# Reloading the shared wo0/f2 weight tiles from the sync engine's DMA queue instead of the GpSimd queue

A Trainium2 kernel in raw Bass, reviewed for correctness before it was run.

## The reference

~~~python
import numpy as np
import jax
import jax.numpy as jnp
def _softmax(x, axis=-1):
    return jax.nn.softmax(x, axis=axis)
def _gelu(x):
    return jax.nn.gelu(x, approximate=True)
def _silu(x):
    return jax.nn.silu(x)
def _sigmoid(x):
    return jax.nn.sigmoid(x)
def _layernorm(x, axis=-1, eps=1e-05):
    m = jnp.mean(x, axis=axis, keepdims=True)
    v = jnp.var(x, axis=axis, keepdims=True)
    return (x - m) / jnp.sqrt(v + eps)
def _scatter_add(tgt, idx, src, axis=0):
    return tgt.at[idx].add(src)
def _segment_sum(src, seg, n):
    return jax.ops.segment_sum(src, seg, n)
kernel_name = 'mk_xattn_seq_d2_seqx_r4_fa158f'
def setup_inputs(seed: int=0):
    np.random.seed(seed)
    _w = jnp.asarray
    def _rec_inputs():
        import jax
        import jax.numpy as jnp
        _rk = jax.random.key(seed)
        x = -0.0002928 + 1 * jax.random.normal(jax.random.fold_in(_rk, 1), (64, 256, 256), jnp.float32)
        _lenS = 256 - jax.random.randint(jax.random.fold_in(_rk, 7), (64,), 0, max(1, 256 // 4) + 1, jnp.int32)
        _lenS2 = 77 - jax.random.randint(jax.random.fold_in(_rk, 8), (64,), 0, max(1, 77 // 4) + 1, jnp.int32)
        _ctx_1024P = jax.random.normal(jax.random.fold_in(_rk, 11), (64, 16, 256), jnp.float32)
        _ctx_1024c = jax.random.dirichlet(jax.random.fold_in(_rk, 511), 0.3 * jnp.ones((16,), jnp.float32), (64, 77))
        _ctx_1024t = jnp.einsum('bsk,bkd->bsd', _ctx_1024c, _ctx_1024P)
        _ctx_1024t = _ctx_1024t * jax.lax.rsqrt(jnp.mean(jnp.square(_ctx_1024t)) + 1e-12) * 0.953939
        ctx_1024 = -1.39393e-06 + 0.999914 * (_ctx_1024t + 0.3 * jax.random.normal(jax.random.fold_in(_rk, 611), (64, 77, 256), jnp.float32))
        return (x, ctx_1024)
    x, ctx_1024 = _rec_inputs()
    def _L0_xattn_setup():
        import jax, jax.numpy as jnp
        import numpy as np
        B, Q, KV = (2, 512, 512)
        D_MODEL = 256
        N_HEADS = 16
        D_KV = 64
        EPS = 1e-06
        key = jax.random.key(seed)
        ks = jax.random.split(key, 7)
        s = 0.02
        return {'hidden_states': jax.random.normal(ks[0], (B, Q, D_MODEL), jnp.float32), 'key_value_states': jax.random.normal(ks[1], (B, KV, D_MODEL), jnp.float32), 'wq': jax.random.normal(ks[2], (D_MODEL, N_HEADS * D_KV), jnp.float32) * s, 'wk': jax.random.normal(ks[3], (D_MODEL, N_HEADS * D_KV), jnp.float32) * s, 'wv': jax.random.normal(ks[4], (D_MODEL, N_HEADS * D_KV), jnp.float32) * s, 'wo': jax.random.normal(ks[5], (N_HEADS * D_KV, D_MODEL), jnp.float32) * s, 'norm_w': jnp.ones((D_MODEL,), jnp.float32)}
    _L0_xattn_all = _L0_xattn_setup()
    _L0_xattn_in = {k: v for k, v in _L0_xattn_all.items() if k in ('wq', 'wk', 'wv', 'wo', 'norm_w')}
    del _L0_xattn_all
    def _L1_xattn_setup():
        import jax, jax.numpy as jnp
        import numpy as np
        B, T, SE, C, H = (2, 512, 512, 256, 16)
        HS = C // H
        EPS = 1e-05
        def _ln(x, g, b):
            mu = jnp.mean(x, axis=-1, keepdims=True)
            var = jnp.mean(jnp.square(x - mu), axis=-1, keepdims=True)
            return (x - mu) * jax.lax.rsqrt(var + EPS) * g + b
        def _mha(q_in, kv_in, wq, bq, wk, bk, wv, bv, causal):
            q = jnp.einsum('btc,hcd->bhtd', q_in, wq) + bq[None, :, None, :]
            k = jnp.einsum('bsc,hcd->bhsd', kv_in, wk) + bk[None, :, None, :]
            v = jnp.einsum('bsc,hcd->bhsd', kv_in, wv) + bv[None, :, None, :]
            scores = jnp.einsum('bhtd,bhsd->bhts', q, k) * q.shape[-1] ** (-0.5)
            if causal:
                t, s = (scores.shape[-2], scores.shape[-1])
                mask = jnp.tril(jnp.ones((t, s), bool))
                scores = jnp.where(mask, scores, -jnp.inf)
            p = jax.nn.softmax(scores, axis=-1)
            o = jnp.einsum('bhts,bhsd->bhtd', p, v)
            b_, h_, t_, d_ = o.shape
            return o.transpose(0, 2, 1, 3).reshape(b_, t_, h_ * d_)
        key = jax.random.key(seed)
        ks = iter(jax.random.split(key, 40))
        nrm = lambda shape, s=0.02: jax.random.normal(next(ks), shape, jnp.float32) * s
        inp = {'x_e': jax.random.normal(next(ks), (B, SE, C), jnp.float32), 'x': jax.random.normal(next(ks), (B, T, C), jnp.float32), 'mq_w': nrm((H, C, HS)), 'mq_b': nrm((H, HS)), 'mk_w': nrm((H, C, HS)), 'mk_b': nrm((H, HS)), 'mv_w': nrm((H, C, HS)), 'mv_b': nrm((H, HS)), 'm_proj_w': nrm((C, C)), 'm_proj_b': nrm((C,)), 'cq_w': nrm((H, C, HS)), 'cq_b': nrm((H, HS)), 'ck_w': nrm((H, C, HS)), 'ck_b': nrm((H, HS)), 'cv_w': nrm((H, C, HS)), 'cv_b': nrm((H, HS)), 'c_proj_w': nrm((C, C)), 'c_proj_b': nrm((C,)), 'f_w1': nrm((C, 4 * C)), 'f_b1': nrm((4 * C,)), 'f_w2': nrm((4 * C, C)), 'f_b2': nrm((C,)), 'ln1_g': jnp.ones((C,), jnp.float32), 'ln1_b': jnp.zeros((C,), jnp.float32), 'ln2_g': jnp.ones((C,), jnp.float32), 'ln2_b': jnp.zeros((C,), jnp.float32), 'ln3_g': jnp.ones((C,), jnp.float32), 'ln3_b': jnp.zeros((C,), jnp.float32)}
        return inp
    _L1_xattn_all = _L1_xattn_setup()
    _L1_xattn_in = {k: v for k, v in _L1_xattn_all.items() if k in ('mq_w', 'mq_b', 'mk_w', 'mk_b', 'mv_w', 'mv_b', 'm_proj_w', 'm_proj_b', 'cq_w', 'cq_b', 'ck_w', 'ck_b', 'cv_w', 'cv_b', 'c_proj_w', 'c_proj_b', 'f_w1', 'f_b1', 'f_w2', 'f_b2', 'ln1_g', 'ln1_b', 'ln2_g', 'ln2_b', 'ln3_g', 'ln3_b')}
    del _L1_xattn_all
    return {'x': x, 'ctx_1024': ctx_1024, 'L0_xattn_wq': _L0_xattn_in['wq'], 'L0_xattn_wk': _L0_xattn_in['wk'], 'L0_xattn_wv': _L0_xattn_in['wv'], 'L0_xattn_wo': _L0_xattn_in['wo'], 'L0_xattn_norm_w': _L0_xattn_in['norm_w'], 'L1_xattn_mq_w': _L1_xattn_in['mq_w'], 'L1_xattn_mq_b': _L1_xattn_in['mq_b'], 'L1_xattn_mk_w': _L1_xattn_in['mk_w'], 'L1_xattn_mk_b': _L1_xattn_in['mk_b'], 'L1_xattn_mv_w': _L1_xattn_in['mv_w'], 'L1_xattn_mv_b': _L1_xattn_in['mv_b'], 'L1_xattn_m_proj_w': _L1_xattn_in['m_proj_w'], 'L1_xattn_m_proj_b': _L1_xattn_in['m_proj_b'], 'L1_xattn_cq_w': _L1_xattn_in['cq_w'], 'L1_xattn_cq_b': _L1_xattn_in['cq_b'], 'L1_xattn_ck_w': _L1_xattn_in['ck_w'], 'L1_xattn_ck_b': _L1_xattn_in['ck_b'], 'L1_xattn_cv_w': _L1_xattn_in['cv_w'], 'L1_xattn_cv_b': _L1_xattn_in['cv_b'], 'L1_xattn_c_proj_w': _L1_xattn_in['c_proj_w'], 'L1_xattn_c_proj_b': _L1_xattn_in['c_proj_b'], 'L1_xattn_f_w1': _L1_xattn_in['f_w1'], 'L1_xattn_f_b1': _L1_xattn_in['f_b1'], 'L1_xattn_f_w2': _L1_xattn_in['f_w2'], 'L1_xattn_f_b2': _L1_xattn_in['f_b2'], 'L1_xattn_ln1_g': _L1_xattn_in['ln1_g'], 'L1_xattn_ln1_b': _L1_xattn_in['ln1_b'], 'L1_xattn_ln2_g': _L1_xattn_in['ln2_g'], 'L1_xattn_ln2_b': _L1_xattn_in['ln2_b'], 'L1_xattn_ln3_g': _L1_xattn_in['ln3_g'], 'L1_xattn_ln3_b': _L1_xattn_in['ln3_b']}
def reference(x, ctx_1024, L0_xattn_wq, L0_xattn_wk, L0_xattn_wv, L0_xattn_wo, L0_xattn_norm_w, L1_xattn_mq_w, L1_xattn_mq_b, L1_xattn_mk_w, L1_xattn_mk_b, L1_xattn_mv_w, L1_xattn_mv_b, L1_xattn_m_proj_w, L1_xattn_m_proj_b, L1_xattn_cq_w, L1_xattn_cq_b, L1_xattn_ck_w, L1_xattn_ck_b, L1_xattn_cv_w, L1_xattn_cv_b, L1_xattn_c_proj_w, L1_xattn_c_proj_b, L1_xattn_f_w1, L1_xattn_f_b1, L1_xattn_f_w2, L1_xattn_f_b2, L1_xattn_ln1_g, L1_xattn_ln1_b, L1_xattn_ln2_g, L1_xattn_ln2_b, L1_xattn_ln3_g, L1_xattn_ln3_b):
    import jax
    import jax.numpy as jnp
    def _L0_xattn_ref(hidden_states, key_value_states, wq, wk, wv, wo, norm_w):
        import jax, jax.numpy as jnp
        import numpy as np
        B, Q, KV = (2, 512, 512)
        D_MODEL = 256
        N_HEADS = 16
        D_KV = 64
        EPS = 1e-06
        var = jnp.mean(jnp.square(hidden_states), axis=-1, keepdims=True)
        normed = hidden_states * jax.lax.rsqrt(var + EPS) * norm_w
        b, q_len, _ = hidden_states.shape
        kv_len = key_value_states.shape[1]
        def split_heads(x):
            return x.reshape(b, -1, N_HEADS, D_KV).transpose(0, 2, 1, 3)
        q = split_heads(normed @ wq)
        k = split_heads(key_value_states @ wk)
        v = split_heads(key_value_states @ wv)
        scores = jnp.einsum('bhqd,bhkd->bhqk', q, k)
        attn = jax.nn.softmax(scores.astype(jnp.float32), axis=-1).astype(scores.dtype)
        ctx = jnp.einsum('bhqk,bhkd->bhqd', attn, v)
        ctx = ctx.transpose(0, 2, 1, 3).reshape(b, q_len, N_HEADS * D_KV)
        attn_out = ctx @ wo
        return hidden_states + attn_out
    def _L1_xattn_ref(x_e, x, mq_w, mq_b, mk_w, mk_b, mv_w, mv_b, m_proj_w, m_proj_b, cq_w, cq_b, ck_w, ck_b, cv_w, cv_b, c_proj_w, c_proj_b, f_w1, f_b1, f_w2, f_b2, ln1_g, ln1_b, ln2_g, ln2_b, ln3_g, ln3_b):
        import jax, jax.numpy as jnp
        import numpy as np
        B, T, SE, C, H = (2, 512, 512, 256, 16)
        HS = C // H
        EPS = 1e-05
        def _ln(x, g, b):
            mu = jnp.mean(x, axis=-1, keepdims=True)
            var = jnp.mean(jnp.square(x - mu), axis=-1, keepdims=True)
            return (x - mu) * jax.lax.rsqrt(var + EPS) * g + b
        def _mha(q_in, kv_in, wq, bq, wk, bk, wv, bv, causal):
            q = jnp.einsum('btc,hcd->bhtd', q_in, wq) + bq[None, :, None, :]
            k = jnp.einsum('bsc,hcd->bhsd', kv_in, wk) + bk[None, :, None, :]
            v = jnp.einsum('bsc,hcd->bhsd', kv_in, wv) + bv[None, :, None, :]
            scores = jnp.einsum('bhtd,bhsd->bhts', q, k) * q.shape[-1] ** (-0.5)
            if causal:
                t, s = (scores.shape[-2], scores.shape[-1])
                mask = jnp.tril(jnp.ones((t, s), bool))
                scores = jnp.where(mask, scores, -jnp.inf)
            p = jax.nn.softmax(scores, axis=-1)
            o = jnp.einsum('bhts,bhsd->bhtd', p, v)
            b_, h_, t_, d_ = o.shape
            return o.transpose(0, 2, 1, 3).reshape(b_, t_, h_ * d_)
        h = _mha(_ln(x, ln1_g, ln1_b), _ln(x, ln1_g, ln1_b), mq_w, mq_b, mk_w, mk_b, mv_w, mv_b, causal=True)
        x = x + h @ m_proj_w + m_proj_b
        h = _mha(_ln(x, ln2_g, ln2_b), x_e, cq_w, cq_b, ck_w, ck_b, cv_w, cv_b, causal=False)
        x = x + h @ c_proj_w + c_proj_b
        h = jax.nn.relu(_ln(x, ln3_g, ln3_b) @ f_w1 + f_b1) @ f_w2 + f_b2
        return x + h
    x = _L0_xattn_ref(x, ctx_1024, L0_xattn_wq, L0_xattn_wk, L0_xattn_wv, L0_xattn_wo, L0_xattn_norm_w)
    x = _L1_xattn_ref(ctx_1024, x, L1_xattn_mq_w, L1_xattn_mq_b, L1_xattn_mk_w, L1_xattn_mk_b, L1_xattn_mv_w, L1_xattn_mv_b, L1_xattn_m_proj_w, L1_xattn_m_proj_b, L1_xattn_cq_w, L1_xattn_cq_b, L1_xattn_ck_w, L1_xattn_ck_b, L1_xattn_cv_w, L1_xattn_cv_b, L1_xattn_c_proj_w, L1_xattn_c_proj_b, L1_xattn_f_w1, L1_xattn_f_b1, L1_xattn_f_w2, L1_xattn_f_b2, L1_xattn_ln1_g, L1_xattn_ln1_b, L1_xattn_ln2_g, L1_xattn_ln2_b, L1_xattn_ln3_g, L1_xattn_ln3_b)
    return x
_drawn_inputs = setup_inputs
def setup_inputs(seed=0):
    import zlib
    import numpy as np
    out = dict(_drawn_inputs(seed))
    spreads = {'L0_xattn_norm_w': (1.0, 0.6),
     'L1_xattn_ln1_g': (1.0, 0.6),
     'L1_xattn_ln1_b': (0.0, 0.771),
     'L1_xattn_ln2_g': (1.0, 0.6),
     'L1_xattn_ln2_b': (0.0, 0.8),
     'L1_xattn_ln3_g': (1.0, 0.6),
     'L1_xattn_ln3_b': (0.0, 0.574)}
    factors = {'L1_xattn_mq_w': 8.0,
     'L1_xattn_mq_b': 29.982,
     'L1_xattn_mk_w': 8.0,
     'L1_xattn_mk_b': 64.0,
     'L1_xattn_mv_b': 8.0,
     'L1_xattn_m_proj_b': 2.783,
     'L1_xattn_cq_w': 8.0,
     'L1_xattn_cq_b': 51.959,
     'L1_xattn_ck_w': 8.0,
     'L1_xattn_ck_b': 64.0,
     'L1_xattn_cv_b': 8.0,
     'L1_xattn_c_proj_b': 3.078,
     'L1_xattn_f_b1': 6.392,
     'L1_xattn_f_b2': 2.946}
    for name, (base, spread) in spreads.items():
        noise = np.random.default_rng([zlib.crc32(name.encode()), seed]).standard_normal(out[name].shape)
        drawn = base * np.exp(spread * noise) if base else spread * noise
        out[name] = jnp.asarray(drawn.astype(out[name].dtype))
    for name, factor in factors.items():
        out[name] = (out[name] * factor).astype(out[name].dtype)
    return out
~~~

## The kernel before

This version passed the check below.

Parts that the change does not touch are left out, as marked.

~~~python
from contextlib import ExitStack
import concourse.bass as bass
from concourse import mybir
ALU = mybir.AluOpType
ACT = mybir.ActivationFunctionType
AX_X = mybir.AxisListType.X
AX_XY = mybir.AxisListType.XY
F32 = mybir.dt.float32
F32R = mybir.dt.float32r
BF16 = mybir.dt.bfloat16
P = 128
EPS_RMS = 1e-6
EPS_LN = 1e-5
MASKED = -1e30
RINGS = {"bank": 8, "split": 1, "chain": 1, "max": 1, "masked": 1, "summed": 1}
FIRST = 24
USES = {
    "stat": {"chain": 2}, "rms": {"chain": 3}, "norm": {}, "turn": {"bank": 1, "split": 1},
    "q0": {"bank": 1}, "k0": {"bank": 1}, "v0": {"bank": 1}, "ctx": {"bank": 1, "split": 1},
    "qs0": {"bank": 1, "max": 1, "summed": 1, "chain": 1}, "ln": {"chain": 2}, "mt": {"bank": 1},
    "tr0": {"bank": 1}, "pv0": {"bank": 1, "split": 1}, "wo": {"bank": 1},
    "ck": {"bank": 1}, "cv": {"bank": 1}, "q1": {"bank": 1}, "k1": {"bank": 1}, "v1": {"bank": 1},
# ... lines 23 to 27 left out
LOOP_ORDER_TEXT = """
# ... lines 29 to 37 left out
ACT_ORDER_TEXT = """
# ... lines 39 to 45 left out
DVE_ORDER_TEXT = """
# ... lines 47 to 74 left out
LOOP_ORDER, STAGES, BANKS = steps(LOOP_ORDER_TEXT)
ACT_ORDER, DVE_ORDER = parts_of(ACT_ORDER_TEXT), parts_of(DVE_ORDER_TEXT)
# ... lines 77 to 113 left out
SUMMED = {1: ("qsA", "qsB"), 2: ("qs2",)}
CARRIED_SUMS = [step for step in LOOP_ORDER for k in SUMMED
                if step[0] in SUMMED[k] and (STAGES[step] + 1) % 3 < (STAGES["ln", k] + 1) % 3]
CARRIED = [(p, step) for step in LOOP_ORDER for p in sources(step) if (STAGES[p] + 1) % 3 < (STAGES[step] + 1) % 3]
def signals(order):
    inside = set(order)
    given = {r: [] for r in RINGS}
# ... lines 121 to 143 left out
    return given
def slot_uses(order):
    uses = {r: [0] * n for r, n in RINGS.items()}
    for r, given in signals(order).items():
# ... lines 148 to 150 left out
class Counts:
    def __init__(self, order, before, per_turn, turn, past=None, settle=False, after=()):
        self.past, self.settle = past, settle
        self.after = after
        self.of = {step: {"place": k, **{r: [None] * n for r, n in USES[step[0]].items()}} for k, step in enumerate(order)}
        self.seen = set()
        for ring, given in signals(order).items():
            at = [0] * RINGS[ring]
            for step, j, s in given:
                at[s] += 1
                value, total = before[ring][s] + at[s], sum(before[ring]) + sum(at)
                if per_turn is not None:
                    value = turn * per_turn[ring][s] + value
                    total = turn * sum(per_turn[ring]) + total
                self.of[step][ring][j] = (s, value, total)
    def next(self, step):
        self.seen.add(step)
        return self.of[step]
    def source(self, step, reader):
        if STAGES[step] == STAGES[reader]:
            return self.of.get(step)
        return self.past.of.get(step) if self.past else None
def wait(eng, sem, value):
    if not (isinstance(value, int) and value < 1):
        eng.wait_ge(sem, value)
def decoder(nc, x, ctx, w, out):
    NB, T, C = x.shape
    S = ctx.shape[1]
    H = 16
    KT = C // P
    TT = T // P
    D0 = w["wq0"].shape[1] // H
    D1 = C // H
    M0 = H * D0 // P
    MF = w["f1"].shape[1] // P
    assert (T, C, S, D0, D1) == (256, 256, 77, 64, 16)
    def part(*stages):
        return [step for step in LOOP_ORDER if stage_of(step) in stages]
    parts = [(part(2), 1, (None, None, 0)), (part(0, 2), 1, (0, None, 1)), (LOOP_ORDER, NB - 3, None),
             (LOOP_ORDER, 1, (NB - 2, NB - 3, NB - 1)),
             (part(0, 1), 1, (NB - 1, NB - 2, None)), (part(1), 1, (None, NB - 1, None))]
    before = {r: [FIRST if r == "bank" else 0] * n for r, n in RINGS.items()}
    turns = []
    for order, count, batch in parts:
        uses = slot_uses(order)
        turns.append((order, before, uses, count, batch))
        before = {r: [a + count * b for a, b in zip(before[r], uses[r])] for r in RINGS}
    with ExitStack() as stack:
        def sb(name, shape, dt=F32):
            return stack.enter_context(nc.sbuf_tensor(name, shape, dt))
        def sem(name):
            return stack.enter_context(nc.semaphore(name))
        ps = stack.enter_context(nc.psum_tensor("ps", [P, 8, 512], F32))
        split_names = ("wq0", "wv0", "mq", "mk", "mv", "mp", "cq", "cv", "cp", "f1")
        wh, wl = {}, {}
        for n in split_names:
            rows, cols = w[n].shape
            wh[n] = sb("hi_" + n, [P, rows // P, cols], F32R)
            wl[n] = sb("lo_" + n, [P, rows // P, cols], F32R)
        wk0 = sb("wk0", [P, KT, H * D0])
        tail_h, tail_l = sb("tail_h", [P, M0, C], F32R), sb("tail_l", [P, M0, C], F32R)
        for n in ("wo0", "f2"):
            wh[n], wl[n] = tail_h, tail_l
        parted = {n: nc.dram_tensor("parted_" + n, [2, P, M0, C], F32, kind="Internal").ap() for n in ("wo0", "f2")}
        wck = sb("wck", [P, KT, C])
        ident = sb("ident", [P, P])
        causal, causalT = sb("causal", [P, P], BF16), sb("causalT", [P, P], BF16)
        small = sb("small", [P, 20])
        parity, minus_half, msq = small[:, 0:2], small[:, 2:4], small[:, 4:6]
        veps, rstd = (small[:, a:a + 6].rearrange("p (s t) -> p s t", t=TT) for a in (6, 12))
        passed = sb("passed", [P, TT])
        bias_h, minus_bias = sb("bias_h", [P, MF]), sb("minus_bias", [P, MF])
        qbias = sb("qbias", [P, 2, KT])
        kbias = sb("kbias", [P, 2, KT, 2])
        row = sb("row", [P, 3, C])
        head_of32 = sb("head_of32", [P, H], F32R)
        xin = sb("xin", [P, TT, C])
        cin = sb("cin", [P, C])
        stats = sb("stats", [P, 3, TT, 6])
        mv = sb("mv", [P, 3, TT, 2])
        xTh, xTl = sb("xTh", [P, KT, T], F32R), sb("xTl", [P, KT, T], F32R)
        cT = sb("cT", [P, KT, S])
        cTh, cTl = sb("cTh", [P, KT, S], F32R), sb("cTl", [P, KT, S], F32R)
        q0T = sb("q0T", [P, M0, T])
        k0bd = sb("k0bd", [P, M0, 2, S])
        v0 = sb("v0", [P, H * D0])
        coTh, coTl = sb("coTh", [P, M0, T], F32R), sb("coTl", [P, M0, T], F32R)
        kcbd = sb("kcbd", [P, KT, 2, S])
        vc = sb("vc", [P, H // 2, 3 * D1])
        x1 = sb("x1", [P, TT, C])
        xr = sb("xr", [P, TT, C])
        xs = sb("xs", [P, TT, C])
        z = sb("z", [P, TT, C])
        zTh, zTl = sb("zTh", [P, KT, T], F32R), sb("zTl", [P, KT, T], F32R)
        z1 = sb("z1", [P, TT, C])
        z1Th, z1Tl = sb("z1Th", [P, KT, T], F32R), sb("z1Tl", [P, KT, T], F32R)
        q1T = sb("q1T", [P, KT, T])
        k1bd = sb("k1bd", [P, KT, 2, T])
        v1 = sb("v1", [P, TT, H // 2, 3 * D1])
        y = xr
        negmax = [sb(f"negmax{i}", [P, TT, H]) for i in range(2)]
        sums = [sb(f"sums{i}", [P, TT, H]) for i in range(2)]
        logs = sb("logs", [P, TT, H])
        mparts = sb("mparts", [P, TT, 4, 2, H], F32R)
        maxT = sb("maxT", [P, T], F32R)
        over = sb("over", [P, TT, H])
        rows0 = sb("rows0", [P, 2, 4 * S])
        probs0 = sb("probs0", [P, 4, 512])
        probs1 = sb("probs1", [P, 8, 512])
        hTh, hTl = coTh, coTl
        gain = probs0[:, 0, 0:4 * KT].rearrange("p (g k) -> p g k", k=KT)
        shift = probs0[:, 1, 0:3 * KT].rearrange("p (g k) -> p g k", k=KT)
        bias = probs0[:, 2, 0:6 * KT].rearrange("p (g k) -> p g k", k=KT)
        stage_w = [probs1[:, 4 * i:4 * i + 4, :].rearrange("p a b -> p (a b)") for i in range(2)]
        full = [sem(f"full{i}") for i in range(RINGS["bank"])]
        free = [sem(f"free{i}") for i in range(RINGS["bank"])]
        maxed, masked = sem("maxed"), sem("masked")
# ... lines 268 to 277 left out
        y_ready, y_stored = sem("y_ready"), sem("y_stored")
        parts_out, summed_up = sem("parts_out"), sem("summed_up")
        tail_in = {"wo": sem("wo_in"), "f2": sem("f2_in")}
        w_in = [sem("w_in0"), sem("w_in1")]
# ... lines 282 to 289 left out
        WEIGHTS = [("wq0", 0, None), ("wv0", None, None), ("f1", 3, 2),
                   ("mq", 1, 0), ("mk", 1, 0), ("mv", 1, 0), ("cq", 2, 1), ("cv", None, None),
                   ("mp", None, None), ("cp", None, None), ("wo0", None, None), ("f2", None, None)]
        BIAS = {"mq": 0, "mk": 1, "mv": 2, "cq": 3}
# ... lines 294 to 298 left out
        def orders(eng, run):
            past = None
            for k, (order, before, uses, count, batch) in enumerate(turns):
# ... lines 302 to 305 left out
                else:
                    with eng.Fori(0, NB - 3) as i:
                        earlier = {r: [a - b for a, b in zip(before[r], uses[r])] for r in RINGS}
                        run(order, Counts(order, before, uses, i, Counts(order, earlier, uses, i), False, order),
                            (i + 1, i, i + 2))
                    last = {r: [a + (count - 1) * b for a, b in zip(before[r], uses[r])] for r in RINGS}
                    past = Counts(order, last, None, 0)
        def probs_slot(step, r):
            n = step[0]
            if n == "tr0":
                return probs0[:, 2 * r + step[2] % 2, :]
            return probs1[:, (4 if n == "skB" or n == "sk2" and step[1] == 0 else 0) + r, :]
        def rows_of_four(t, g):
            if t == 0:
                return rows0[:, g % 2, :]
            return q0T[:, 2 * g:2 * g + 2, :].rearrange("p a q -> p (a q)")[:, 0:4 * S]
        def norm_place(k, b, t):
            return (2, b * 2 + t + 1) if k == 1 else (1, b * 4 + 2 * k - 4 + t + 1)
        def split_tile(step):
            if step[0] == "ctx":
                return cTh[:], cTl[:], KT, S
            if step == ("turn", 0):
                return xTh[:], xTl[:], KT, T
            if step[0] == "pv0":
                return coTh[:, 2 * step[1]:2 * step[1] + 2, :], coTl[:, 2 * step[1]:2 * step[1] + 2, :], 2, T
            if step[0] == "pv":
                return zTh[:, step[2]:step[2] + 1, :], zTl[:, step[2]:step[2] + 1, :], 1, T
            ts = slice(step[2] * P, step[2] * P + P)
            if step[1] == 1:
                return z1Th[:, :, ts], z1Tl[:, :, ts], KT, P
            return zTh[:, :, ts], zTl[:, :, ts], KT, P
        block = stack.enter_context(nc.Block())
        @block.sync
        def _(sp):
            small = [(gain, "gains"), (shift, "shifts"), (bias, "biases"), (bias_h[:], "f1b"), (wk0[:], "wk0"),
                     (wck[:], "ck")]
            for tile, n in small:
                src = w[n]
                if n in ("wk0", "ck"):
                    src = src.rearrange("(k p) n -> p k n", p=P)
                sp.dma_start(tile, src).then_inc(consts_in, 16)
            sp.dma_start(row[:, :, :], w["rows"].unsqueeze(0).to_broadcast([P, 3, C])).then_inc(consts_in, 16)
            for i, (n, _g, _s) in enumerate(WEIGHTS):
                if i >= 2:
                    sp.wait_ge(w_free[i % 2], i // 2)
                    sp.wait_ge(w_bias, i - 1)
                sp.dma_start(staged(i), w[n].rearrange("(k p) n -> p k n", p=P)).then_inc(w_in[i % 2], 16)
            sp.dma_start(xin[:], x_v[0]).then_inc(x_in, 16)
            sp.dma_start(x1[:], x_v[0]).then_inc(xres_in, 16)
            sp.dma_start(cin[0:S, :], ctx[0]).then_inc(c_in, 16)
            def store_parts(n, value):
                i = [m for m, _, _ in WEIGHTS].index(n)
                sp.wait_ge(w_free[i % 2], i // 2 + 1)
                sp.dma_start(parted[n][0], tail_h[:].bitcast(F32)).then_inc(parts_out, 16)
                sp.dma_start(parted[n][1], tail_l[:].bitcast(F32)).then_inc(parts_out, 16)
                sp.wait_ge(parts_out, value)
            store_parts("wo0", 32)
            store_parts("f2", 64)
            def run(order, c, batch):
                for step in order:
                    b, u, n = batch[stage_of(step)], c.next(step), step[0]
                    more = not isinstance(b, int) or b + 1 < NB
                    if step == ("turn", 0) and more:
                        sp.wait_ge(x_used, b + 1)
                        sp.dma_start(xin[:], x_at(x_v, b + 1)).then_inc(x_in, 16)
                    elif n == "ctx" and more:
                        sp.wait_ge(c_used, b + 1)
                        sp.dma_start(cin[0:S, :], context_at(b + 1)).then_inc(c_in, 16)
                    elif n == "proj" and step[1] == 1 and ("proj", 1, 1 - step[2]) in c.seen and more:
                        sp.wait_ge(x1_used, b + 1)
                        sp.dma_start(x1[:], x_at(x_v, b + 1)).then_inc(xres_in, 16)
                    elif n == "f2" and (n, 1 - step[1]) in c.seen:
                        sp.wait_ge(y_ready, b * 2 + 2)
                        sp.dma_start(x_at(out_v, b), y[:]).then_inc(y_stored, 16)
            def x_at(tensor, b):
                if isinstance(b, int):
                    return tensor[b]
                return tensor[bass.ds(b, 1)].rearrange("a p t c -> (a p) t c")
            def context_at(b):
                return ctx[b] if isinstance(b, int) else ctx[bass.ds(b, 1)].rearrange("a s c -> (a s) c")
            orders(sp, run)
            sp.wait_ge(y_stored, 16 * NB + 16)
        @block.gpsimd
        def _(pool):
            nc.gpsimd.memset(ident[:], 0.0).then_inc(consts_made, 1)
            nc.gpsimd.memset(causal[:], 0.0).then_inc(consts_made, 1)
            nc.gpsimd.memset(causalT[:], 0.0).then_inc(consts_made, 1)
            nc.gpsimd.memset(minus_half[:], -0.5).then_inc(consts_made, 1)
            nc.gpsimd.memset(vc[:], 0.0).then_inc(consts_made, 1)
            nc.gpsimd.memset(v1[:], 0.0).then_inc(consts_made, 1)
            nc.gpsimd.memset(k0bd[:], 0.0).then_inc(consts_made, 1)
            pool.wait_ge(consts_made, 7)
            nc.gpsimd.affine_select(out=ident[:], in_=ident[:], compare_op=ALU.not_equal, fill=1.0, base=0,
                                    pattern=[[-1, P]], channel_multiplier=1).then_inc(consts_made, 1)
            nc.gpsimd.affine_select(out=causal[:], in_=causal[:], compare_op=ALU.is_ge, fill=MASKED, base=0,
                                    pattern=[[-1, P]], channel_multiplier=1).then_inc(consts_made, 1)
            nc.gpsimd.affine_select(out=causalT[:], in_=causalT[:], compare_op=ALU.is_ge, fill=MASKED, base=0,
                                    pattern=[[1, P]], channel_multiplier=-1).then_inc(consts_made, 1)
            def inverse_root(stage, ready, ts):
                pool.wait_ge(stat_ready[stage], ready)
                nc.gpsimd.tensor_tensor(rstd[:, stage, ts], veps[:, stage, ts], minus_half[:, ts],
                                        ALU.pow).then_inc(rstd_ready[stage], 1)
            def load_parts(kind):
                n = "wo0" if kind == "wo" else "f2"
                nc.gpsimd.dma_start(tail_h[:], parted[n][0]).then_inc(tail_in[kind], 16)
                nc.gpsimd.dma_start(tail_l[:], parted[n][1]).then_inc(tail_in[kind], 16)
            pool.wait_ge(parts_out, 64)
            load_parts("wo")
            def run(order, c, batch):
                for step in order:
                    b, u, n = batch[stage_of(step)], c.next(step), step[0]
                    if n == "rms":
                        inverse_root(0, b + 1, slice(0, TT))
                    elif n == "stat":
                        k, t = step[1:]
                        inverse_root(*norm_place(k, b, t), slice(t, t + 1))
                    elif n == "norm" and step[1] > 1:
                        k, t = step[1:]
                        if k == 2 and t == 0:
                            pool.wait_ge(y_stored, b * 16 + 16)
                        pool.wait_ge(stat_ready[1], norm_place(k, b, t)[1])
                        nc.gpsimd.tensor_tensor(xr[:, t, :], xs[:, t, :], row[:, k - 1, :], ALU.add).then_inc(xr_ready, 1)
                        if step == ("norm", 2, 1) and ("wo", 0) in order:
                            load_parts("wo")
                    elif n == "norm" and step[1] == 1:
                        t = step[2]
                        pool.wait_ge(norm_ready[2], b * 2 + t + 1)
                        nc.gpsimd.tensor_tensor(x1[:, t, :], x1[:, t, :], row[:, 0, :], ALU.add).then_inc(x1_ready, 1)
                    if n in ("wo", "f2") and (n, 1 - step[1]) in c.seen:
                        done = {s: v for st in order if st[0] == n for s, v, _ in c.of[st]["bank"]}
                        for s, v in done.items():
                            pool.wait_ge(full[s], v)
                        later = [st[0] for st in (order if n == "wo" else ()) if st[0] == "f2"]
                        later += [st[0] for st in c.after if st[0] in ("wo", "f2")]
                        nc.gpsimd.tensor_tensor(passed[:], minus_half[:], minus_half[:], ALU.mult)
                        if later and not (later[0] == "wo" and ("norm", 2, 1) in c.after):
                            load_parts(later[0])
            orders(pool, run)
        @block.scalar
        def _(act):
            def copy(o, i):
                return nc.scalar.copy(o, i)
            def landed(u, j=0):
                s, v, _ = u["bank"][j]
                act.wait_ge(full[s], v)
                return s
            def value_columns(dst, src, s):
                for e in range(2):
                    ins = copy(dst[:, :, 2 * D1 * e:2 * D1 * e + D1],
                               src.rearrange("p (g e d) -> p e g d", e=2, d=D1)[:, e])
                ins.then_inc(free[s], 1)
            def exponential_sums(u, j, w, heads, width, signal=None):
                (s, _, _), (_, _, total) = u["bank"][j], u["max"][j]
                act.wait_ge(maxed, total)
                for i, (t, h) in enumerate(heads):
                    scores = bank(s)[:, i * width:(i + 1) * width]
                    ins = nc.scalar.activation(scores, scores, ACT.Exp, bias=negmax[w][:, t, h:h + 1],
                                               accum_out=sums[w][:, t, h:h + 1])
                ins.then_inc(signal or free[s], 1)
            def summed(c, reader):
                taken = [c.source(st, reader) for st in LOOP_ORDER if st[0] in SUMMED[reader[1]]]
                last = {}
                for of in taken:
                    for s, v, _ in of["bank"] if of else ():
                        last[s] = v
                for s, v in last.items():
                    act.wait_ge(free[s], v)
            def pair_keys(dst, s, width, which):
                for m in range(KT):
                    for e in range(2):
                        ins = nc.scalar.activation(dst[:, m, e, :], bank(s)[:, m * width:(m + 1) * width], ACT.Identity,
                                                   bias=kbias[:, which, m, e:e + 1], scale=parity[:, e:e + 1])
                ins.then_inc(free[s], 1)
            def run(order, c, batch):
                for step, r in ACT_ORDER:
                    if step not in c.of:
                        continue
                    b, u, n = batch[stage_of(step)], c.next(step), step[0]
                    if n in ("turn", "ctx", "pv", "pv0"):
                        hi, _, rows, cols = split_tile(step)
                        s = landed(u)
                        copy(hi, bank(s)[:, 0:rows * cols].rearrange("p (a b) -> p a b", b=cols)).then_inc(hi_done, 1)
# ... lines 488 to 552 left out
        def _(dve):
            steps = [0]
            def done(ins):
                steps[0] += 1
                ins.then_inc(setup_step, 1)
# ... lines 558 to 566 left out
            for i, (n, g, s) in enumerate(WEIGHTS):
                if n == "f2":
                    dve.wait_ge(parts_out, 32)
                dve.wait_ge(w_in[i % 2], 16 * (i // 2 + 1))
                src = staged(i)
                for k in range(src.shape[1]):
                    if g is None:
                        nc.vector.tensor_copy(wh[n][:, k, :], src[:, k, :]).then_inc(w_hi, 1)
                    else:
                        nc.vector.tensor_scalar(wh[n][:, k, :], src[:, k, :], gain[:, g, k:k + 1], None,
                                                ALU.mult).then_inc(w_hi, 1)
                count = sum(w[m].shape[0] // P for m, _, _ in WEIGHTS[:i + 1])
                dve.wait_ge(w_hi, count)
# ... lines 580 to 584 left out
                if s is not None:
                    dve.wait_ge(bias_products, sum(1 for m in WEIGHTS[:i + 1] if m[2] is not None))
                    cols = src.shape[2] // P
                    dst = bias_h[:, :] if n == "f1" else bias[:, BIAS[n], :]
# ... lines 589 to 612 left out
            def link(u, j, ins):
                _, v, _ = u["chain"][j]
                ins.then_inc(chain, 1)
                dve.wait_ge(chain, v)
            def statistics(u, src, stage, eps, tiles=range(TT)):
                for t in tiles:
                    ins = nc.vector.bn_stats(stats[:, stage, t, :], src[:, t, :])
# ... lines 620 to 632 left out
                ins.then_inc(stat_ready[stage], 1)
            def normalise(src, stage, value, dst, tiles=range(TT)):
                dve.wait_ge(rstd_ready[stage], value)
                for t in tiles:
# ... lines 637 to 642 left out
            def low_part(u, j, hi, lo, a, b, rows=P):
# ... lines 644 to 646 left out
                nc.vector.tensor_tensor(lo, src, hi, ALU.subtract).then_inc(free[s], 1)
            def mask(u, r, heads, tile, at, added):
                s, v, _ = u["bank"][r]
                dve.wait_ge(full[s], v)
                scores = bank(s).rearrange("p (h k) -> p h k", h=heads)[:, :, at:at + P]
                nc.vector.tensor_tensor(scores, scores, tile[:].unsqueeze(1).to_broadcast([P, heads, P]),
                                        ALU.add).then_inc(added, 1)
            def maxima(u, j, dst, heads, width):
                s, v, _ = u["bank"][j]
                if "chain" in u and "summed" not in u:
                    dve.wait_ge(chain, u["chain"][j][1])
                dve.wait_ge(full[s], v)
                nc.vector.tensor_reduce(dst, bank(s)[:, 0:heads * width].rearrange("p (h k) -> p h k", h=heads),
                                        AX_X, ALU.max, negate=True).then_inc(maxed, 1)
            def run(order, c, batch):
                for step, r in DVE_ORDER:
                    if step not in c.of:
# ... lines 664 to 680 left out
                    elif n in ("turn", "ctx", "pv", "pv0"):
                        hi, lo, rows, cols = split_tile(step)
                        if n == "ctx":
                            (s, v, _), = u["bank"]
                            dve.wait_ge(full[s], v)
                            dve.sem_inc(c_used, 1)
                            dve.wait_ge(hi_done, u["split"][0][2])
# ... lines 688 to 692 left out
                    elif n == "qs0":
# ... lines 694 to 701 left out
                        nc.vector.tensor_tensor(rows_of_four(t, g).rearrange("p (h k) -> p h k", h=4),
                                                bank(s)[:, 0:4 * S].rearrange("p (h k) -> p h k", h=4),
                                                over[:, t, hs].unsqueeze(2).to_broadcast([P, 4, S]),
                                                ALU.mult).then_inc(free[s], 1)
                    elif n == "qs2":
                        maxima(u, r, negmax[1][:, step[1], :].rearrange("p (m r e) -> p r m e", m=KT, e=2)[:, r], 4, S)
# ... lines 708 to 727 left out
                    elif n == "wo":
                        (s, v, _), = u["bank"]
                        t = step[1]
                        dve.wait_ge(full[s], v)
                        dve.wait_ge(xres_in, b * 16 + 16)
                        nc.vector.tensor_tensor(x1[:, t, :], bank(s)[:, 0:C], x1[:, t, :],
                                                ALU.add).then_inc(free[s], 1)
                    elif n == "proj":
                        k, t = step[1:]
                        (s, v, _), = u["bank"]
                        dve.wait_ge(full[s], v)
                        if k == 1:
                            dve.wait_ge(x1_ready, b * 2 + t + 1)
# ... lines 741 to 749 left out
                    elif n == "h":
                        (s, v, _), = u["bank"]
                        dve.wait_ge(full[s], v)
                        for m in range(2) if r == 0 else ():
                            k = 2 * step[1] + m
# ... lines 755 to 767 left out
                    elif n == "f2":
                        (s, v, _), = u["bank"]
                        t = step[1]
                        dve.wait_ge(full[s], v)
                        dve.wait_ge(xr_ready, b * 4 + 3 + t)
                        nc.vector.tensor_tensor(y[:, t, :], bank(s)[:, 0:C], xr[:, t, :],
# ... lines 774 to 779 left out
        def _(pe):
# ... lines 781 to 820 left out
            def three(o, lh, ll, rh, rl, first, last):
                pe.matmul(o, lh, rh, start=first, stop=False)
                pe.matmul(o, lh, rl, start=False, stop=False)
                return pe.matmul(o, ll, rh, start=False, stop=last)
            def turn_tiles(s, src, tiles=range(TT)):
                for k in range(KT):
                    for t in tiles:
# ... lines 828 to 831 left out
            def columns_product(u, name, m0, th, tl):
                s = take_bank(u)
                for m in range(2):
                    for k in range(KT):
                        ws = slice((m0 + m) * P, (m0 + m + 1) * P)
                        ins = three(bank(s)[:, m * T:(m + 1) * T], wh[name][:, k, ws], wl[name][:, k, ws],
                                    th[:, k, :], tl[:, k, :], k == 0, k == KT - 1)
                ins.then_inc(full[s], 1)
            def rows_product(u, name, tiles, th, tl):
                s = take_bank(u)
                for i, t in enumerate(tiles):
                    ts = slice(t * P, (t + 1) * P)
                    for k in range(KT):
                        ins = three(bank(s)[:, i * C:(i + 1) * C], th[:, k, ts], tl[:, k, ts],
                                    wh[name][:, k, :], wl[name][:, k, :], k == 0, k == KT - 1)
                ins.then_inc(full[s], 1)
            def tail_product(u, th, tl, t):
                s = take_bank(u)
                ts = slice(t * P, (t + 1) * P)
                for k in range(M0):
                    ins = three(bank(s)[:, 0:C], th[:, k, ts], tl[:, k, ts], tail_h[:, k, :], tail_l[:, k, :],
                                k == 0, k == M0 - 1)
                ins.then_inc(full[s], 1)
            def run(order, c, batch):
                for step in order:
                    b, u, n = batch[stage_of(step)], c.next(step), step[0]
                    if n == "turn":
# ... lines 859 to 863 left out
                        else:
# ... lines 865 to 867 left out
                            ins = turn_tiles(s, z1 if g == 1 else z, range(t, t + 1))
                        ins.then_inc(full[s], 1)
                    elif n == "ctx":
                        s = take_bank(u)
                        pe.wait_ge(c_in, b * 16 + 16)
                        for k in range(KT):
                            ins = pe.transpose(bank(s)[:, k * S:(k + 1) * S], cin[0:S, k * P:(k + 1) * P],
                                               ident[0:S, 0:S])
                        ins.then_inc(full[s], 1)
                    elif n == "q0":
                        landed(c, u, step)
                        columns_product(u, "wq0", 2 * step[1], xTh, xTl)
                    elif n in ("k0", "ck"):
# ... lines 881 to 884 left out
                        for j, m in enumerate(ms):
                            for k in range(KT):
                                ins = pe.matmul(bank(s)[:, j * S:(j + 1) * S], wt[:, k, m * P:(m + 1) * P],
                                                cT[:, k, :], start=(k == 0), stop=(k == KT - 1))
                        ins.then_inc(full[s], 1)
                    elif n in ("v0", "cv"):
                        landed(c, u, step)
                        s = take_bank(u)
                        name, cols = ("wv0", slice(512 * step[1], 512 * step[1] + 512)) if n == "v0" else ("cv", slice(0, C))
                        for k in range(KT):
                            ins = three(bank(s)[0:S, 0:cols.stop - cols.start], cTh[:, k, :], cTl[:, k, :],
                                        wh[name][:, k, cols], wl[name][:, k, cols], k == 0, k == KT - 1)
                        ins.then_inc(full[s], 1)
                    elif n == "qs0":
                        t, g = step[1:]
                        s = take_bank(u)
                        landed(c, u, step)
                        for j in range(2):
                            m = 2 * g + j
                            ins = pe.matmul(bank(s)[:, j * 2 * S:(j + 1) * 2 * S], q0T[:, m, t * P:(t + 1) * P],
                                            k0bd[:, m, :, :], start=True, stop=True)
                        ins.then_inc(full[s], 1)
                    elif n == "qs2":
                        t = step[1]
                        landed(c, u, step)
                        for m in range(KT):
                            for r in range(4):
# ... lines 912 to 915 left out
                                if m == KT - 1:
                                    ins.then_inc(full[s], 1)
                    elif n in ("qsA", "qsB"):
                        landed(c, u, step)
                        for m in range(KT) if n == "qsA" else step[1:2]:
                            for r in range(4):
# ... lines 922 to 928 left out
                                if n == "qsB" or m == KT - 1:
                                    ins.then_inc(full[s], 1)
                    elif n == "mt":
                        s = take_bank(u)
                        pe.wait_ge(m_ready[step[1]], b + 1)
                        for t in range(TT):
                            ins = pe.transpose(bank(s)[:, t * P:(t + 1) * P], mparts[:, t, :, :, :]
                                               .rearrange("p g a h -> p (g a h)").bitcast(F32), ident[:])
                        ins.then_inc(full[s], 1)
                    elif n == "tr0":
                        t, g = step[1:]
                        s = take_bank(u)
                        landed(c, u, step)
                        for j in range(4):
                            ins = pe.transpose(bank(s)[0:S, j * P:(j + 1) * P], rows_of_four(t, g)[:, j * S:(j + 1) * S],
                                               ident[:])
                        ins.then_inc(full[s], 1)
                    elif n == "sk2":
                        m = step[1]
# ... lines 948 to 954 left out
                        for e in range(2):
                            for r in range(4):
# ... lines 957 to 959 left out
                                if e == 1:
                                    ins.then_inc(full[s], 1)
                    elif n in ("skA", "skB"):
                        landed(c, u, step)
# ... lines 964 to 972 left out
                        for j, (m, e) in enumerate(heads):
                            for r in range(4):
# ... lines 975 to 977 left out
                                if j == len(heads) - 1:
                                    ins.then_inc(full[s], 1)
                    elif n == "pv0":
                        i = step[1]
                        s = take_bank(u)
                        landed(c, u, step)
                        for j in range(2):
                            for e in range(2):
                                h = 4 * i + 2 * j + e
                                ins = pe.matmul(bank(s)[D0 * e:D0 * e + D0, j * T:(j + 1) * T], v0[0:S, D0 * h:D0 * h + D0],
                                                probs_slot(("tr0", 0, i), e)[0:S, j * T:(j + 1) * T], start=True, stop=True)
                        ins.then_inc(full[s], 1)
                    elif n == "pv":
                        k, m = step[1:]
# ... lines 992 to 1005 left out
                        for e in range(2 if k == 1 else 0):
                            for r in range(4):
# ... lines 1008 to 1010 left out
                                ins = pe.matmul(bank(s)[rows, P:T], v1[:, 1, h // 2, D1 * e:D1 * e + 32], p, start=False,
                                                stop=(e == 1), skip_group_check=True)
                        ins.then_inc(full[s], 1)
                    elif n == "wo":
                        landed(c, u, step)
                        pe.wait_ge(tail_in["wo"], b * 32 + 32)
                        tail_product(u, coTh, coTl, step[1])
                    elif n == "q1":
# ... lines 1019 to 1036 left out
                    elif n == "f2":
                        landed(c, u, step)
                        pe.wait_ge(tail_in["f2"], b * 32 + 32)
                        tail_product(u, hTh, hTl, step[1])
                if c.settle:
# ... lines 1042 to 1046 left out
def kernel(**inputs):
# ... lines 1048 to 1069 left out
    for name, arr in arrays.items():
        aps[name.removesuffix("_dram")] = nc.dram_tensor(name, arr.shape, mybir.dt.from_np(arr.dtype), kind="ExternalInput").ap()
    out = nc.dram_tensor("out", g["x"].shape, F32, kind="ExternalOutput").ap()
# ... lines 1073 to 1076 left out
~~~

## The change

The tiles `tail_h` and `tail_l` hold the split weights of `wo0` and `f2` in turn, reloaded from `parted` in DRAM. The change moves these reloads from GpSimd to the sync engine, so they no longer cost Pool time for descriptor generation and no longer need the dummy `passed` instruction. The f2 halves are fetched once both `wo` tiles have been multiplied. The wo halves are fetched once `y_ready` shows that both `f2` tiles are finished, just before the output store.

~~~diff
--- before.py
+++ after.py
@@ -217,9 +217,8 @@
         causal, causalT = sb("causal", [P, P], BF16), sb("causalT", [P, P], BF16)
         small = sb("small", [P, 20])
         parity, minus_half, msq = small[:, 0:2], small[:, 2:4], small[:, 4:6]
         veps, rstd = (small[:, a:a + 6].rearrange("p (s t) -> p s t", t=TT) for a in (6, 12))
-        passed = sb("passed", [P, TT])
         bias_h, minus_bias = sb("bias_h", [P, MF]), sb("minus_bias", [P, MF])
         qbias = sb("qbias", [P, 2, KT])
         kbias = sb("kbias", [P, 2, KT, 2])
         row = sb("row", [P, 3, C])
@@ -360,8 +359,13 @@
                 sp.dma_start(parted[n][1], tail_l[:].bitcast(F32)).then_inc(parts_out, 16)
                 sp.wait_ge(parts_out, value)
             store_parts("wo0", 32)
             store_parts("f2", 64)
+            def load_parts(kind):
+                n = "wo0" if kind == "wo" else "f2"
+                for half, tile in enumerate((tail_h, tail_l)):
+                    sp.dma_start(tile[:].bitcast(F32), parted[n][half]).then_inc(tail_in[kind], 16)
+            load_parts("wo")
             def run(order, c, batch):
                 for step in order:
                     b, u, n = batch[stage_of(step)], c.next(step), step[0]
                     more = not isinstance(b, int) or b + 1 < NB
@@ -373,10 +377,18 @@
                         sp.dma_start(cin[0:S, :], context_at(b + 1)).then_inc(c_in, 16)
                     elif n == "proj" and step[1] == 1 and ("proj", 1, 1 - step[2]) in c.seen and more:
                         sp.wait_ge(x1_used, b + 1)
                         sp.dma_start(x1[:], x_at(x_v, b + 1)).then_inc(xres_in, 16)
+                    elif n == "wo" and (n, 1 - step[1]) in c.seen:
+                        for t in range(TT):
+                            s, v, _ = c.of[("wo", t)]["bank"][0]
+                            sp.wait_ge(full[s], v)
+                        later = [st[0] for st in order + list(c.after) if st[0] == "f2"]
+                        load_parts("f2" if later else "wo")
                     elif n == "f2" and (n, 1 - step[1]) in c.seen:
                         sp.wait_ge(y_ready, b * 2 + 2)
+                        if ("wo", 0) in c.after:
+                            load_parts("wo")
                         sp.dma_start(x_at(out_v, b), y[:]).then_inc(y_stored, 16)
             def x_at(tensor, b):
                 if isinstance(b, int):
                     return tensor[b]
@@ -404,14 +416,8 @@
             def inverse_root(stage, ready, ts):
                 pool.wait_ge(stat_ready[stage], ready)
                 nc.gpsimd.tensor_tensor(rstd[:, stage, ts], veps[:, stage, ts], minus_half[:, ts],
                                         ALU.pow).then_inc(rstd_ready[stage], 1)
-            def load_parts(kind):
-                n = "wo0" if kind == "wo" else "f2"
-                nc.gpsimd.dma_start(tail_h[:], parted[n][0]).then_inc(tail_in[kind], 16)
-                nc.gpsimd.dma_start(tail_l[:], parted[n][1]).then_inc(tail_in[kind], 16)
-            pool.wait_ge(parts_out, 64)
-            load_parts("wo")
             def run(order, c, batch):
                 for step in order:
                     b, u, n = batch[stage_of(step)], c.next(step), step[0]
                     if n == "rms":
@@ -424,23 +430,12 @@
                         if k == 2 and t == 0:
                             pool.wait_ge(y_stored, b * 16 + 16)
                         pool.wait_ge(stat_ready[1], norm_place(k, b, t)[1])
                         nc.gpsimd.tensor_tensor(xr[:, t, :], xs[:, t, :], row[:, k - 1, :], ALU.add).then_inc(xr_ready, 1)
-                        if step == ("norm", 2, 1) and ("wo", 0) in order:
-                            load_parts("wo")
                     elif n == "norm" and step[1] == 1:
                         t = step[2]
                         pool.wait_ge(norm_ready[2], b * 2 + t + 1)
                         nc.gpsimd.tensor_tensor(x1[:, t, :], x1[:, t, :], row[:, 0, :], ALU.add).then_inc(x1_ready, 1)
-                    if n in ("wo", "f2") and (n, 1 - step[1]) in c.seen:
-                        done = {s: v for st in order if st[0] == n for s, v, _ in c.of[st]["bank"]}
-                        for s, v in done.items():
-                            pool.wait_ge(full[s], v)
-                        later = [st[0] for st in (order if n == "wo" else ()) if st[0] == "f2"]
-                        later += [st[0] for st in c.after if st[0] in ("wo", "f2")]
-                        nc.gpsimd.tensor_tensor(passed[:], minus_half[:], minus_half[:], ALU.mult)
-                        if later and not (later[0] == "wo" and ("norm", 2, 1) in c.after):
-                            load_parts(later[0])
             orders(pool, run)
         @block.scalar
         def _(act):
             def copy(o, i):
~~~

## The check

The check is the build for the chip, then a run in the instruction-level simulator with its race detector on. The run must end, and the outputs must be finite and agree with the reference within bounds. The ways it can end:

A. it passes
B. a data race: two accesses to the same memory (SBUF, PSUM or DRAM) that nothing orders, a PSUM bank conflict among them
C. a semaphore race: a wait that different increments can meet, or an increment or clear that is not ordered with a wait and can change what the wait sees
D. deadlock or hang: instructions wait on each other for ever, whether the build finds the cycle, the simulator stops, or the run times out
E. NaN or inf turns up in an output or on the way
F. wrong values: finite, but they differ from the reference by more than the check allows
G. a read of memory that was never written or still holds another tile's data, or an access out of bounds
H. the build refuses the kernel: no space, an operand or instruction that the hardware rules do not allow, or a check of the builder such as low-precision accumulation
I. the chip stops the program with an error

## The review, before the run

**Setup.** Both `store_parts` calls wait on `parts_out` (32, then 64) before SP reaches `load_parts("wo")`. The DRAM copies are therefore complete and `tail_h`/`tail_l` are free. Safe.

**Overwriting the tail tiles.** The wo-to-f2 reload waits on `full[s]` of both `wo` tiles, and `full` is raised by the last matmul of each. The f2-to-wo reload waits on `y_ready` at `b * 2 + 2`. DVE raises that only after its own wait on `full`, so PE has finished reading. No race here.

**Completion counts.** Each load adds 2 × 16 to `tail_in[kind]`, and PE waits for `b * 32 + 32`. Two halves cannot be mistaken for one. But every batch needs its own load of each kind: 64 of wo and 64 of f2.

**Types.** `tile[:].bitcast(F32)` makes both sides F32. The Trainium skill's DMA page says a float32r destination counts as a cast, and casts are GpSimd only, so the bitcast is needed. The bits stored are already rounded, so the values are unchanged. A builder rule about how float32r matmul operands are produced is a small remaining risk.

**Other buffers.** `xr`/`y` are still guarded by `y_stored`, and `x1` by `x1_used` and `xres_in`. Removing `passed` affects nothing else.

**Which load follows which use (least trusted).** The turns are part(2), part(0,2), 61 loop trips, one more LOOP_ORDER, part(0,1), part(1). `f2` finishes the last batch, so it is in stage 1.

The old code fixes the order. It reloaded wo at `("norm", 2, 1)`, which precedes `f2` of the same batch. For `f2` to find its own weights, that load, then `wo`, then the f2 load must all come before `f2` in a trip. So `wo` stands before `f2` in LOOP_ORDER. It belongs to a later batch, in stage 0 or 2; in stage 1, `norm 2` would fall between `wo` and `f2` of one batch and destroy the f2 weights.

Take `wo` in stage 0:
- Setup loads wo, so `tail_in["wo"]` is 32.
- In part(0,2), `wo` of batch 0 runs. SP evaluates `later = [st[0] for st in order + list(c.after) if st[0] == "f2"]`. This order holds no `f2`, but `c.after` is LOOP_ORDER, which does, so SP loads **f2**.
- In loop trip 0, PE reaches `wo` of batch 1 and waits for `tail_in["wo"]` ≥ 64. It is 32.
- The only later wo load sits after `f2` of that trip, which PE reaches only after `wo`. SP itself is at `sp.wait_ge(full[s], v)` for this same `wo`. Neither can move.

The old code took the first of wo/f2 in `c.after`, found wo, and left its load to `("norm", 2, 1)` in the loop. The new test asks only whether any f2 exists later, not which comes next.

With `wo` in stage 2, the `else "wo"` branch covers part(2). Then part(0,2) makes the same choice after batch 1. `tail_in["wo"]` stands at 64 while batch 2 needs 96, and the same cycle forms.

Totals confirm it independently of position:
- Stage 0: wo loads are 1 + 61 + 1 = 63, because `("wo", 0) in c.after` is false after part(0,1). 64 are needed.
- Stage 2: wo loads are 1 + 1 + 61 = 63, and f2 loads are also 63. 64 of each are needed.

The old code reloaded f2 after `f2` when the next turn held only `f2`; the new `f2` branch never does.

Before the stall, all accesses are ordered and nothing unwritten is read. The run should simply stop with PE on `tail_in["wo"]` and SP on `full`.

Chances: A 6%, B 3%, C 2%, D 73%, E 1%, F 2%, G 1%, H 11%, I 1%.

Forecast: D

## The result

The version deadlocked.

~~~text
DeadlockException: Deadlock detected!
simulate(): machine quiescent with 8 timeline(s) still parked — deadlock:
  core 0 I-256: parked on SemWait { wait: SyncWait { sync_type: semaphore, id: 135, ant_name: Some("stat_ready2"), wait_mode: sem_ge_reg, wait_value: None, wait_reg: Some("Pool_tmp_253") }, receive_overhead_ns: 35 }
  core 0 I-258: parked on DeviceAcquire { device: Engine { engine: Pool, component: WAIT_STAGE }, role: OTHER, parts: DeviceParts { mask: 65535, mode: 0 } }
  core 0 I-260: parked on DeviceAcquire { device: Engine { engine: Pool, component: WAIT_STAGE }, role: OTHER, parts: DeviceParts { mask: 65535, mode: 0 } }
  core 0 I-4519: parked on SemWait { wait: SyncWait { sync_type: semaphore, id: 148, ant_name: Some("wo_in"), wait_mode: sem_ge_reg, wait_value: None, wait_reg: Some("PE_tmp_4515") }, receive_overhead_ns: 12 }
  core 0 I-6974: parked on SemWait { wait: SyncWait { sync_type: semaphore, id: 102, ant_name: Some("full2"), wait_mode: sem_ge_reg, wait_value: None, wait_reg: Some("SP_tmp_139") }, receive_overhead_ns: 0 }
  core 0 I-6999: parked on SemWait { wait: SyncWait { sync_type: semaphore, id: 102, ant_name: Some("full2"), wait_mode: sem_ge_reg, wait_value: None, wait_reg: Some("DVE_tmp_2276") }, receive_overhead_ns: 11 }
  core 0 I-766: parked on SemWait { wait: SyncWait { sync_type: semaphore, id: 106, ant_name: Some("full6"), wait_mode: sem_ge_reg, wait_value: None, wait_reg: Some("Activation_tmp_763") }, receive_overhead_ns: 8 }
  core 0 I-768: parked on DeviceAcquire { device: Engine { engine: Activation, component: WAIT_STAGE }, role: OTHER, parts: DeviceParts { mask: 65535, mode: 0 } }
  Core 0: PE waits for SP, SP waits for PE.
  The program has branches, so an instruction said to be still to come may never run.
  Core 0: PE is stuck at I-4519 (RegisterAlu, just before kernel.py:817): wo_in (Sem148) is 32 and must be >= 64. SP I-160 (DMACopy, kernel.py:366) would add 16, but comes 6 instructions after I-6974, where SP is stuck; 3 more instructions would add to it.
  Core 0: SP is stuck at I-6974 (FusedRegOps, just before kernel.py:366): full2 (Sem102) is 42 and must be >= 43. PE I-4322 (Matmult, kernel.py:819) adds 1 on each pass of its loop, and PE is stuck in that loop at I-4519; 45 more instructions would add to it.
  Core 0: DVE is stuck at I-6999 (FusedRegOps, just before kernel.py:728): full2 (Sem102) is 42 and must be >= 43. PE I-4322 (Matmult, kernel.py:819) adds 1 on each pass of its loop, and PE is stuck in that loop at I-4519; 45 more instructions would add to it.
[cut]
~~~

## The repair

A later version passed the same check. Against the failing version:

~~~diff
--- before.py
+++ after.py
@@ -376,24 +376,25 @@
                         sp.wait_ge(c_used, b + 1)
                         sp.dma_start(cin[0:S, :], context_at(b + 1)).then_inc(c_in, 16)
                     elif n == "proj" and step[1] == 1 and ("proj", 1, 1 - step[2]) in c.seen and more:
                         sp.wait_ge(x1_used, b + 1)
                         sp.dma_start(x1[:], x_at(x_v, b + 1)).then_inc(xres_in, 16)
                     elif n == "wo" and (n, 1 - step[1]) in c.seen:
                         for t in range(TT):
                             s, v, _ = c.of[("wo", t)]["bank"][0]
                             sp.wait_ge(full[s], v)
-                        later = [st[0] for st in order + list(c.after) if st[0] == "f2"]
-                        load_parts("f2" if later else "wo")
+                        later = [st[0] for st in order if st[0] == "f2"] + [st[0] for st in c.after if st[0] in ("wo", "f2")]
+                        load_parts(later[0])
                     elif n == "f2" and (n, 1 - step[1]) in c.seen:
                         sp.wait_ge(y_ready, b * 2 + 2)
-                        if ("wo", 0) in c.after:
-                            load_parts("wo")
+                        later = [st[0] for st in c.after if st[0] in ("wo", "f2")]
+                        if later:
+                            load_parts(later[0])
                         sp.dma_start(x_at(out_v, b), y[:]).then_inc(y_stored, 16)
             def x_at(tensor, b):
                 if isinstance(b, int):
                     return tensor[b]
                 return tensor[bass.ds(b, 1)].rearrange("a p t c -> (a p) t c")
             def context_at(b):
                 return ctx[b] if isinstance(b, int) else ctx[bass.ds(b, 1)].rearrange("a s c -> (a s) c")
             orders(sp, run)
             sp.wait_ge(y_stored, 16 * NB + 16)
~~~

## Why

**The fault.** It lies in what SP loads after `wo`:

`later = [st[0] for st in order + list(c.after) if st[0] == "f2"]`
`load_parts("f2" if later else "wo")`

This asks whether any `f2` exists in this turn or the next. The question that matters is which of `wo` and `f2` reads `tail_h` and `tail_l` next.

**Where it stops.** PE waits with `pe.wait_ge(tail_in["wo"], b * 32 + 32)`. The tool shows `wo_in (Sem148) is 32 and must be >= 64`, so b is 1, and PE is in the loop. Loop batches are `(i + 1, i, i + 2)` for stages 0, 1 and 2. Stage 2 cannot give b = 1. Stage 1 would not hang, because each trip would load f2 after `wo` and wo after `f2`. So `wo` is in stage 0 and the stall is in trip 0.

**How it gets there.**
- Setup calls `load_parts("wo")`, so `tail_in["wo"]` is 32.
- In part(0, 2), PE multiplies `wo` of batch 0. That order has no `f2`, but `c.after`, the loop's order, has one, so SP loads f2.
- In trip 0, `wo` of batch 1 comes before `f2` of batch 0. It needs 64, and the count is 32.

**The cycle, in code order.**
- On PE, the wait on `tail_in["wo"]` stands before the `wo` matmuls, which raise `full2`.
- On SP, the wait on `full[s]` in the `wo` branch stands before `load_parts`. The next wo load comes later still, in the `f2` branch, behind `y_ready`.
- SP holds at `full2`, 42 of 43, which PE's later matmuls would raise. PE holds at `wo_in`, which SP's later DMA would raise.

The tool agrees: SP's `kernel.py:366`, the DMA in `load_parts`, comes 6 instructions after SP's stop. DVE waits on the same `full2` as a consequence. The tool names only PE and SP as the cycle, so Pool and Activation are taken to be stalled downstream.

**The repair.** In the `wo` branch, `later` becomes `f2` in this order, followed by the `wo` and `f2` steps of `c.after` in sequence, and SP loads `later[0]`. In part(0, 2) this gives wo, so SP issues the load that brings 64 before its trip 0. This is the line that removes the reported deadlock.

The `f2` branch now loads `later[0]` instead of only ever wo. In the loop and in the single LOOP_ORDER turn the result is the same as before. It differs after part(0, 1), whose next turn, part(1), holds only `f2`. With the first change alone (not run), f2 loads would be 61 + 1 + 1 = 63, and the last `f2` would need 64 × 32 = 2048 against 2016. That would be a second hang, so both changes are needed.

With both changes the loads match the uses:
- wo: 1 + 1 + 61 + 1 = 64.
- f2: 61 + 1 + 1 + 1 = 64.

This is a cure: each load precedes the tile's next use, and every wait stays in place.

**Not the cause.** Moving the loads to SP, the `bitcast(F32)`, the removal of `passed`, and the placing of the load before the output store all remain in the passing version.

**Not settled by print.** `LOOP_ORDER_TEXT` and lines 302 to 305 are left out. That `wo` precedes `f2` in a trip, and that `c.after` is the next turn's order, are inferred from the old code, the counts and the cycle. If `f2` came first in the trip, its branch would have loaded wo in time.

## On a chip

Yes: the chip would hang too, because PE and SP each wait for a semaphore value that only the other's later instructions can bring about. This rests on the code and on the Trainium skill's page on debugging hangs, which lists unsatisfiable semaphore waits as a cause of kernel hangs; no chip run is shown.

## The review in hindsight

The review was right, in letter and in cause. The deciding step was evaluating `later` for part(0, 2) with the next turn's contents: "This order holds no `f2`, but `c.after` is LOOP_ORDER, which does, so SP loads **f2**." From there it predicted trip 0, a count of 32 against 64, and SP stopped at `sp.wait_ge(full[s], v)` for the same `wo`. The tool printed the same numbers and the same two engines.

It worked out both stages that `wo` could have, since the order text is left out. The tool's 64 selects stage 0. Counting all loads against all uses gave a check that came out short in either of those two stages.

Its further remark, that the new `f2` branch never reloads f2 when the next turn holds only `f2`, is the second thing the repair changes. Its remaining doubt about the float32r operands is closed by the passing version, which keeps the bitcast.

## What to carry to other kernels

When one buffer holds two contents in turn, check that each reload picks the content whose use comes next in program order; asking whether a use exists somewhere later is a different question. Work this out at every turn boundary, including prologue to loop and the last turns, where the steady pattern does not hold. Then count the loads of each kind against the uses of each kind over the whole run, because a shortage of one load is enough to stop a consumer that waits on a cumulative count.
